# A change to a kernel

A Trainium2 kernel in raw Bass. Each change is traced through the code before it is run; then its result is given, and at the end why.

## The inputs

From the reference program:

~~~python
kernel_name = 'mk_macaron_d1_jaxref_r4_932f1e'
_drawn_inputs = setup_inputs
def setup_inputs(seed: int=0):
    np.random.seed(seed)
    _w = jnp.asarray
    def _L0_attn_setup():
        import jax, jax.numpy as jnp
        from jax import lax
        import numpy as np
        INPUT_DIM, STATE_DIM, CONV_K, EXPAND = (256, 16, 4, 2)
        INNER = INPUT_DIM * EXPAND
        BATCH, SEQ = (2, 512)
        key = jax.random.key(seed)
        ks = jax.random.split(key, 6)
        x = jax.random.normal(ks[0], (BATCH, SEQ, INPUT_DIM), jnp.float32)
        W_in = jax.random.normal(ks[1], (2 * INNER, INPUT_DIM), jnp.float32) * 0.02
        conv_w = jax.random.normal(ks[2], (INNER, 1, CONV_K), jnp.float32) * 0.1
        conv_b = jnp.zeros((INNER,), jnp.float32)
        A_log = jax.random.normal(ks[3], (INNER, STATE_DIM), jnp.float32)
        D = jnp.ones((INNER,), jnp.float32)
        W_out = jax.random.normal(ks[4], (INPUT_DIM, INNER), jnp.float32) * 0.02
        return {'x': x, 'W_in': W_in, 'conv_w': conv_w, 'conv_b': conv_b, 'A_log': A_log, 'D': D, 'W_out': W_out}
    _L0_attn_in = _L0_attn_setup()
    def _L0_ffn_setup():
        import jax, jax.numpy as jnp
        import numpy as np
        SINKHORN_ITERS = 8
        TEMPERATURE = 1.0
        EPS = 1e-06
        def sinkhorn(t):
            t = jnp.log(jnp.clip(t, EPS)) / TEMPERATURE
            for _ in range(SINKHORN_ITERS):
                t = t - jax.nn.logsumexp(t, axis=-2, keepdims=True)
                t = t - jax.nn.logsumexp(t, axis=-1, keepdims=True)
            return jnp.exp(t)
        key = jax.random.key(seed)
        k1, k2, k3 = jax.random.split(key, 3)
        B, N, D, E = (4, 1024, 256, 8)
        x = jax.random.normal(k1, (B, N, D), dtype=jnp.float32)
        gate_w = jax.random.normal(k2, (D, E), dtype=jnp.float32) * D ** (-0.5)
        experts = jax.random.normal(k3, (E, D, D), dtype=jnp.float32) * D ** (-0.5)
        return {'x': x, 'gate_w': gate_w, 'experts': experts}
    _L0_ffn_in = _L0_ffn_setup()
    _d = {'L0_attn_x': _L0_attn_in['x'], 'L0_attn_W_in': _L0_attn_in['W_in'], 'L0_attn_conv_w': _L0_attn_in['conv_w'], 'L0_attn_conv_b': _L0_attn_in['conv_b'], 'L0_attn_A_log': _L0_attn_in['A_log'], 'L0_attn_D': _L0_attn_in['D'], 'L0_attn_W_out': _L0_attn_in['W_out'], 'L0_ffn_gate_w': _L0_ffn_in['gate_w'], 'L0_ffn_experts': _L0_ffn_in['experts']}
    _x0 = _d['L0_attn_x']
    _d['L0_attn_x'] = jax.random.normal(jax.random.fold_in(jax.random.key(seed), 1), (8, 2048, 256), dtype=_x0.dtype)
    del _x0
    return _d
def setup_inputs(seed=0):
    import zlib
    import numpy as np
    out = dict(_drawn_inputs(seed))
    spreads = {'L0_attn_conv_b': (0.0, 0.1), 'L0_attn_D': (1.0, 0.592)}
    factors = {'L0_attn_A_log': 7.58}
    for name, (base, spread) in spreads.items():
        noise = np.random.default_rng([zlib.crc32(name.encode()), seed]).standard_normal(out[name].shape)
        drawn = base * np.exp(spread * noise) if base else spread * noise
        out[name] = jnp.asarray(drawn.astype(out[name].dtype))
    for name, factor in factors.items():
        out[name] = (out[name] * factor).astype(out[name].dtype)
    return out
~~~

## The kernel

This version passes the check below. Parts that the changes do not touch are left out, as marked.

~~~python
from contextlib import ExitStack
import numpy as np
import concourse.bass as bass
from concourse import mybir
ALU = mybir.AluOpType
ACT = mybir.ActivationFunctionType
F32 = mybir.dt.float32
BF16 = mybir.dt.bfloat16
I32 = mybir.dt.int32
U32 = mybir.dt.uint32
AX = mybir.AxisListType
P = 128
NB = 8
NT = 2048
D = 256
KD = D // P
T = NT // P
# ... lines 18 to 36 left out
def constants(nc, g, w, ctx):
    def sb(name, shape, dt=F32):
        return ctx.enter_context(nc.sbuf_tensor(name, shape, dt))
# ... lines 40 to 47 left out
    g.w_out = sb("w_out", [P, J, D])
# ... lines 49 to 58 left out
    with ExitStack() as c2:
        zrow = c2.enter_context(nc.sbuf_tensor("zero_row", [E, D], F32))
# ... lines 61 to 66 left out
        def _(pool):
# ... lines 68 to 73 left out
            for out, pattern, base, mult in (
# ... lines 75 to 78 left out
            ):
                nc.gpsimd.iota(out, pattern, base=base, channel_multiplier=mult,
# ... lines 81 to 90 left out
        def _(act):
            act.wait_ge(a_loaded, 16)
            flat = g.neg_a[:].rearrange("p j n -> p (j n)")
            nc.scalar.activation(flat, flat, ACT.Exp).then_inc(a_exp, 1)
            act.wait_ge(a_exp, 1)
            nc.scalar.mul(flat, flat, -1.0)
def route(nc, g, x, tag):
    x_in = x.rearrange("b (p t) d -> b p t d", t=T)
    xn_out = g.normed.rearrange("(b p t) d -> b p t d", p=P, t=T)
    with ExitStack() as ctx:
        held = nc.snapshot_sems()
        rows = ctx.enter_context(nc.sbuf_tensor(f"gate_rows_{tag}", [P, NT // 2], F32))
        with ExitStack() as c1:
            gates_stage(nc, g, x_in, xn_out, rows, tag, c1)
# ... lines 105 to 108 left out
def gates_stage(nc, g, x_in, xn_out, rows, tag, ctx):
    def sb(name, shape, dt=F32):
        return ctx.enter_context(nc.sbuf_tensor(f"{name}_{tag}", shape, dt))
    def sem(name):
        return nc.alloc_semaphore(f"{name}_{tag}")
# ... lines 114 to 119 left out
    rows_ = [sb(f"rows{u}", [P, T, D]) for u in range(U)]
    stats = [sb(f"stats{u}", [P, T, 6]) for u in range(2)]
    moments = [sb(f"moments{u}", [P, T, 2]) for u in range(2)]
    std = [sb(f"std{u}", [P, T]) for u in range(2)]
    shift = [sb(f"shift{u}", [P, T]) for u in range(2)]
    rstd = sb("rstd", [P, T, NB])
    eps = sb("eps", [P, 1])
# ... lines 127 to 149 left out
        sem(n) for n in ("own_made", "probs_ready", "sums_ready", "gates_done", "rows_turned"))
# ... lines 151 to 153 left out
    eps_set, summed, wide_set, stats_done, moments_done, std_done, rstd_done, shift_done = (
        sem(n) for n in ("eps_set", "gate_summed", "wide_gate_set", "stats_done", "moments_done", "std_done", "rstd_done",
                         "shift_done"))
    normed, turns_done, logits_done, rows_copied, logits_turned, scaled = (
        sem(n) for n in ("normed", "turns_done", "logits_done", "logit_rows_copied", "logits_turned", "logits_scaled"))
# ... lines 159 to 169 left out
    def _(sp):
        for i in range(PARTS):
            sp.dma_start(rows_[0][:, i * TP:(i + 1) * TP, :], x_in[0][:, i * TP:(i + 1) * TP, :]).then_inc(first_in[i], 16)
        for b in range(1, U):
            sp.dma_start(rows_[b][:], x_in[b]).then_inc(row_in[b], 16)
# ... lines 175 to 181 left out
        for b in range(NB):
            sp.wait_ge(normed, (b + 1) * T)
            sp.dma_start(xn_out[b], rows_[b % U][:]).then_inc(row_out[b % U], 16)
            if b >= 1 and b - 1 + U < NB:
                sp.wait_ge(row_out[(b - 1) % U], ((b - 1) // U + 1) * 16)
                sp.dma_start(rows_[(b - 1) % U][:], x_in[b - 1 + U]).then_inc(row_in[(b - 1) % U], 16)
# ... lines 188 to 195 left out
    def _(dve):
# ... lines 197 to 201 left out
        def scales(b):
            dve.wait_ge(std_done, b + 1)
            nc.vector.reciprocal(rstd[:, :, b], std[b % 2][:]).then_inc(rstd_done, 1)
            dve.wait_ge(rstd_done, b + 1)
            nc.vector.scalar_tensor_tensor(shift[b % 2][:], moments[b % 2][:, :, 0], -1.0, rstd[:, :, b],
                                           ALU.mult, ALU.mult).then_inc(shift_done, 1)
        nc.vector.memset(eps[:], LN_EPS).then_inc(eps_set, 1)
# ... lines 209 to 214 left out
        for k in range(KD):
            nc.vector.scalar_tensor_tensor(wide[:, k, R - E:R], ps_turn[NB4 - 1][:, 0:E], -1.0 / D, g.gate_w[:, k, :],
                                           ALU.mult, ALU.add).then_inc(wide_set, 1)
        for b in range(NB):
            for t in range(T):
                if t == 0 or (b == 0 and t % TP == 0):
                    dve.wait_ge(*landed(b, t))
                if t == 0 and b >= 2:
                    dve.wait_ge(moments_done, (b - 1) * T)
                nc.vector.bn_stats(stats[b % 2][:, t, :], rows_[b % U][:, t, :]).then_inc(stats_done, 1)
                if b and t == TP:
                    scales(b - 1)
                if t % 4 == 3:
                    copy(b, t // 4 * 2)
            dve.wait_ge(stats_done, (b + 1) * T)
# ... lines 230 to 232 left out
            for t in range(T):
                nc.vector.bn_aggr(moments[b % 2][:, t, :], stats[b % 2][:, t, :]).then_inc(moments_done, 1)
        scales(NB - 1)
# ... lines 236 to 239 left out
        scale = rstd[:].rearrange("p t b -> p (t b)")
        half = T * NB // 2
        for h in range(2):
            s = slice(h * half, (h + 1) * half)
            dve.wait_ge(logits_turned, (h + 1) * T // 2)
            nc.vector.tensor_tensor(flat[:, s, :], ps_turn[h][:].rearrange("p (q e) -> p q e", e=E),
                                    scale[:, s].unsqueeze(2).to_broadcast([P, half, E]), ALU.mult).then_inc(scaled, 1)
# ... lines 247 to 249 left out
        def scale_of_experts(h, i):
# ... lines 251 to 253 left out
            nc.vector.tensor_tensor(expert_scale[h][:].rearrange("q b e -> q (b e)"), inverse[h][:],
                                    own[:].rearrange("q b e -> q (b e)"), ALU.mult).then_inc(expert_done[h], 1)
        def sums_of_tokens(h, i):
            part = slice(h * HB, (h + 1) * HB)
            dve.wait_ge(scale_spread[h], i + 1)
            nc.vector.tensor_tensor(scaled_p[:, :, part, :].rearrange("p t b e -> p t (b e)"),
                                    probs[:, :, part, :].rearrange("p t b e -> p t (b e)"),
                                    ps_scale[h].unsqueeze(1).to_broadcast([P, T, HB * E]), ALU.mult
# ... lines 262 to 264 left out
        def scale_of_tokens(h, i):
            part = slice(h * HB, (h + 1) * HB)
# ... lines 267 to 281 left out
        for k in range(2):
            half = slice(k * T // 2, (k + 1) * T // 2)
            nc.vector.tensor_tensor(gates[:, :, k, :, :], scaled_p[:, half, :, :],
                                    r[:, half, :].unsqueeze(3).to_broadcast([P, T // 2, NB, E]), ALU.mult
# ... lines 286 to 289 left out
    def _(act):
# ... lines 291 to 295 left out
        def deviation(b):
            act.wait_ge(moments_done, (b + 1) * T)
            nc.scalar.activation(std[b % 2][:], moments[b % 2][:, :, 1], ACT.Sqrt, bias=eps[:, 0:1]).then_inc(std_done, 1)
        def normalise(b, t):
            if t == 0:
                act.wait_ge(shift_done, b + 1)
                act.wait_ge(turns_done, (b + 1) * G2)
            nc.scalar.activation(rows_[b % U][:, t, :], rows_[b % U][:, t, :], ACT.Identity,
                                 bias=shift[b % 2][:, t:t + 1], scale=rstd[:, t, b:b + 1]).then_inc(normed, 1)
        act.wait_ge(eps_set, 1)
        for b in range(NB):
            for i in range(1, G2, 2):
                copy(b, i)
                if b and i == 1:
                    deviation(b - 1)
# ... lines 311 to 313 left out
        deviation(NB - 1)
# ... lines 315 to 384 left out
def top_stage(nc, g, rows, tag, ctx):
    def sb(name, shape, dt=F32):
        return ctx.enter_context(nc.sbuf_tensor(f"{name}_{tag}", shape, dt))
    def sem(name):
        return nc.alloc_semaphore(f"{name}_{tag}")
# ... lines 390 to 401 left out
        sem(n) for n in ("half_turned", "half_copied", "mirrored", "merge_step"))
# ... lines 403 to 406 left out
        sem(n) for n in ("maxed", "indexed", "replaced", "idx_converted", "slots_turned",
                         "tokens_copied", "gates_copied2"))
# ... lines 409 to 419 left out
    def _(dve):
        for k in range(M // 8):
            s = slice(8 * k, 8 * k + 8)
# ... lines 423 to 448 left out
        def index_shift(ab, eq, gp, one, two, filler):
            after(ab, gp)
            a = step_of(nc.vector.tensor_tensor(one, buf_gap, buf_above, ALU.mult))
            after(eq, gp)
            b = step_of(nc.vector.scalar_tensor_tensor(two, buf_gap, 0.0, buf_equal, ALU.min, ALU.mult))
# ... lines 454 to 461 left out
        ab = step_of(nc.vector.tensor_tensor(buf_above, yv, xv, ALU.is_gt))
        eq = step_of(nc.vector.tensor_tensor(buf_equal, yv, xv, ALU.is_equal))
        after(moved_i)
        gp = step_of(nc.vector.tensor_tensor(buf_gap, yi, xi, ALU.subtract))
        high = step_of(nc.vector.tensor_tensor(merged_v[0][:], xv, yv, ALU.max))
        shift, _ = index_shift(ab, eq, gp, swap[:], other[:], lambda: 0)
        after(shift)
# ... lines 469 to 474 left out
        ab = step_of(nc.vector.tensor_tensor(pairs(above, 0), pairs(merged_v[0], 1), pairs(merged_v[0], 0), ALU.is_gt))
        for n in range(1, M.bit_length()):
# ... lines 477 to 481 left out
            eq = step_of(nc.vector.tensor_tensor(buf_equal, pairs(v, 1), pairs(v, 0), ALU.is_equal))
            after(high_i, low_i)
            gp = step_of(nc.vector.tensor_tensor(buf_gap, pairs(i, 1), pairs(i, 0), ALU.subtract))
            high = step_of(nc.vector.tensor_tensor(pairs(v2, 0), pairs(v, 0), pairs(v, 1), ALU.max))
            shift, low = index_shift(ab, eq, gp, one, two, lambda: step_of(
                nc.vector.tensor_tensor(pairs(v2, 1), pairs(v, 0), pairs(v, 1), ALU.min)))
            if d > 1:
                after(high, low)
                d = d // 2
                ab = step_of(nc.vector.tensor_tensor(pairs(above, 0), pairs(v2, 1), pairs(v2, 0), ALU.is_gt))
                d = M >> n
            after(shift)
# ... lines 494 to 504 left out
    def _(act):
        act.wait_ge(moved, 2)
        nc.scalar.mul(g.slot_gate[:].rearrange("p b (e h) -> p (b e) h", h=NH),
# ... lines 508 to 537 left out
def split_tokens(nc, g, dve, k):
# ... lines 539 to 551 left out
    nc.vector.tensor_tensor(by_half, by_half, g.rank_of[:].unsqueeze(1).unsqueeze(3).to_broadcast([P, R, NH, T]), ALU.mult
# ... lines 553 to 569 left out
def rank_tokens(nc, g, dve, k):
    dve.wait_ge(k.part_used, R * NH)
    for half in range(2):
        rows = slice(half * (R // 2), (half + 1) * (R // 2))
        ranks = k.ps[half][:].rearrange("p (r t) -> p r t", t=T)
        nc.vector.scalar_tensor_tensor(k.key[:, rows, :], ranks, float(E),
                                       g.expert_of[:, rows].unsqueeze(2).to_broadcast([P, R // 2, T]), ALU.mult, ALU.add
                                       ).then_inc(k.key_step, 1)
    for half in range(2):
        rows = slice(half * (R // 2), (half + 1) * (R // 2))
        ranks = k.ps[half][:].rearrange("p (r t) -> p r t", t=T)
        dve.wait_ge(k.key_step, half + 1)
        nc.vector.scalar_tensor_tensor(k.key[:, rows, :], ranks, 0.0, k.key[:, rows, :], ALU.is_gt, ALU.mult
# ... lines 583 to 587 left out
def mixer(nc, g, x, ctx):
    def sb(name, shape, dt=F32):
        return ctx.enter_context(nc.sbuf_tensor(name, shape, dt))
    def sem(name):
        return nc.alloc_semaphore(name)
    def ps(name):
        return ctx.enter_context(nc.psum_tensor(name, [P, CH], F32))
    TH = T // 2
    NF, NC = 3, 4
    NS, NX, NY, NOUT = 6, 3, 2, 2
# ... lines 598 to 604 left out
    JOIN = (BACK + TH + 1, BACK + T + 1)
    STATS = (27, 36)
# ... lines 607 to 611 left out
    STEP = {9: 1, 27: 2, 43: 3, 59: 4}
    SQUARE = 12
    SCALE = (29, 38)
    TURN = {31: (0, 1), 33: (2, 3), 37: (4, 5), 39: (6, 7)}
    TURNED = {36: (0, 1), 41: (2, 3), 43: (4, 5), 45: (6, 7)}
    state = [sb(f"state{i}", [P, NT]) for i in range(NF + NC)]
    conv_in = sb("conv_in", [P, KC - 1 + NT])
    tap = sb("tap", [P, J * KC, P])
    xc = [sb(f"xc{i}", [P, NT]) for i in range(J)]
    res = [sb(f"res{i}", [P, NT]) for i in range(2)]
    delta = [sb(f"delta{i}", [P, NT]) for i in range(2)]
    drive = [sb(f"drive{i}", [P, NT]) for i in range(2)]
    x1 = sb("x1", [P, T, D])
    x1t = sb("x1t", [P, KD, NT])
    rows_out = [sb(f"rows_out{i}", [P, 2, D]) for i in range(NOUT)]
    END = NB - 1
    END_PUT = {55: (0, 1, 2), 57: (3, 4), 59: (5, 6), 61: (7,)}
    END_COPY = {59: (0, 1), 61: (2,), 62: (3,), 63: (4, 5, 6, 7)}
    END_ADD = {61: 0, 63: 1}
    picked = [sb(f"picked{i}", [P, D]) for i in range(NX)]
    picked_t = [sb(f"picked_t{i}", [P, KD, P]) for i in range(2)]
    routed = [sb(f"routed{i}", [P, D]) for i in range(NY)]
    expert = [sb(f"expert{i}", [P, KD, D]) for i in range(2)]
    slot_now = sb("slot_now", [P, SL], I32)
    gate_now = sb("gate_now", [P, SL])
    row_now = sb("row_now", [P, T], I32)
    stats = sb("m_stats", [P, T, 6])
# ... lines 639 to 644 stand in the diff
    ps_proj = [ps(f"ps_proj{i}") for i in range(2)]
    def out_bank(r, last):
        return ps_rows[1 - r % 2 if last else 1]
    ps_rows = [ps(f"ps_rows{i}") for i in range(2)]
    decay_ready = sem("decay_ready")
    state_ready = sem("state_ready")
    pair_added = [sem(f"pair_added{i}") for i in range(NC)]
    pair_used, sum_opened, sum_begun = sem("pair_used"), sem("sum_opened"), sem("sum_begun")
    setup = sem("m_setup")
    ssm_done, ssm_copied, conv_done, conv_copied = (sem(n) for n in ("ssm_done", "ssm_copied", "conv_done", "conv_copied"))
    res_done, res_copied, res_gated, xc_done, soft_step, soft_done, drive_done = (
        sem(n) for n in ("res_done", "res_copied", "res_gated", "xc_done", "soft_step", "soft_done", "drive_done"))
    step_added = [sem(f"step_added{i}") for i in range(2)]
    gated, y_done, out_done, out_copied = (sem(n) for n in ("gated", "y_done", "out_done", "out_copied"))
    now_set, rows_set = sem("now_set"), sem("rows_set")
    picked_in = [sem(f"picked_in{i}") for i in range(NX)]
    pick_turned, pick_copied, expert_done, routed_scaled = (
        sem(n) for n in ("pick_turned", "pick_copied", "expert_done", "routed_scaled"))
    expert_in = [sem(f"expert_in{i}") for i in range(2)]
    early_expert_in, x1_joined, early_step = sem("early_expert_in"), sem("x1_joined"), sem("early_step_added")
    early_x_in = [sem(f"early_x_in{i}") for i in range(2)]
    early_pick_in = [sem(f"early_pick_in{i}") for i in range(SL // 2)]
    early_back_in = [sem(f"early_back_in{i}") for i in range(T // 2)]
    early_normed = [sem(n) for n in ("early_normed_act", "early_normed_dve")]
    early_copied = [sem(n) for n in ("early_copied_act", "early_copied_dve")]
    routed_out = [sem(f"routed_out{i}") for i in range(NY)]
    back_in = [sem(f"back_in{i}") for i in range(2)]
    x_in = [sem(f"m_x_in{i}") for i in range(2)]
    x1_stored = [sem(f"x1_stored{i}") for i in range(2)]
# ... lines 674 to 679 stand in the diff
    x_v = x.rearrange("b (p t) d -> b p t d", t=T)
    x2_v = g.x2.rearrange("b (p t) d -> b p t d", t=T)
    routed_v = g.routed[0].rearrange("(m e) d -> e m d", e=E)
    G2 = T // 2
    def early(first, s):
        return state[first + s // TH][:, s % TH * D:(s % TH + 1) * D]
    def early_expert(e):
        return xc[e // 4][:, e % 4 * KD * D:(e % 4 + 1) * KD * D].rearrange("p (k d) -> p k d", k=KD)
    table = RankTable(ints=[drive[1][:, i * P:(i + 1) * P].bitcast(I32) for i in range(2)],
                      floats=[drive[1][:, (2 + i) * P:(3 + i) * P] for i in range(2)],
                      at_tile=res[0][:, 0:NT // 2].bitcast(BF16).rearrange("p (q t) -> p q t", t=T),
                      at_part=[res[1][:, i * CH:(i + 1) * CH].bitcast(BF16).rearrange("p (q n) -> p q n", n=P) for i in range(4)],
                      key=drive[0][:, 0:R * T].rearrange("p (r t) -> p r t", t=T),
                      won=drive[0][:, R * T:R * T + NB * T].rearrange("p (b t) -> p b t", t=T),
                      ps=ps_proj, sem=sem, tag="head")
    PICKED, ROUTED, BROUGHT, NORMED = 0, 2, 4, 0
    ON_ACT = T - 4
    AHEAD = 6
    GROUP = (0, 0, 1, 2, 3, 4, 6)
    none = g.ones[0:1, :].bitcast(BF16)
    GO = G2 // 1
    x1_half = [x1[:, i * TH:(i + 1) * TH, :].rearrange("p t d -> p (t d)") for i in range(2)]
    xc_now = [x1_half[1], xc[3][:], xc[2][:], xc[3][:]]
    y_now = [xc[0][:], res[1][:], xc[2][:], xc[1][:]]
    gate_of = [res[0], res[1], res[0], xc[1]]
    WHEN = {
        ("ssm", 3): (27, 33, 33, 34),
# ... lines 707 to 748 left out
    def end_rows(k):
        if k < G2:
            return x1[:, 2 * k:2 * k + 2, :].rearrange("p t d -> p (t d)")
        r = k - G2
        return delta[r // 4][:, r % 4 * 2 * D:(r % 4 + 1) * 2 * D]
# ... lines 754 to 774 left out
    def _(sp):
# ... lines 776 to 786 left out
        def store_x1(nb):
            for i in range(2):
                sp.wait_ge(x_in[i], nb * 16)
                sp.dma_start(x2_v[bass.ds(nb, 1), :, i * TH:(i + 1) * TH, :].rearrange("a p t d -> p (a t) d"),
                             x1[:, i * TH:(i + 1) * TH, :]).then_inc(x1_stored[i], 16)
        def body(b, first, more, last):
# ... lines 793 to 805 left out
            if more:
                for i in range(2):
                    sp.wait_ge(x_in[i], (b + 1) * 16)
# ... lines 809 to 813 left out
        for i in range(2):
            sp.dma_start(x1[:, i * TH:(i + 1) * TH, :], x_v[0, :, i * TH:(i + 1) * TH, :]).then_inc(early_x_in[i], 16)
# ... lines 816 to 819 left out
        for i in range(2):
            sp.wait_ge(x1_joined, (i + 1) * TH)
            sp.dma_start(x2_v[0, :, i * TH:(i + 1) * TH, :], x1[:, i * TH:(i + 1) * TH, :]).then_inc(x1_stored[i], 16)
        batches(sp, body)
        for i in range(NOUT):
            sp.wait_ge(x2_added[i], (NB - 1) * 16 * (GO // NOUT))
        sp.wait_ge(end_out, 4 * 16)
    @block.gpsimd
    def _(pool):
# ... lines 829 to 837 left out
        def bring_back(nb, t):
# ... lines 839 to 844 left out
            if t == TH:
                pool.wait_ge(y_done, count((nb - 1) * J + 1))
                pool.sem_inc(g.passed_pool, 1)
            nc.gpsimd.indirect_dma_start(
                out=x1[:, t, :], out_offset=None, in_=g.routed[0],
                in_offset=bass.IndirectOffsetOnAxis(ap=row_now[:, t:t + 1].bitcast(U32), axis=0)
            ).then_inc(back_in[t // TH], 16)
        def add_x(nb, i):
            pool.wait_ge(back_in[i], nb * 16 * TH)
            pool.sem_inc(g.passed_pool, 1)
            nc.gpsimd.dma_start(out=x1[:, i * TH:(i + 1) * TH, :],
                                in_=x_v[bass.ds(nb, 1), :, i * TH:(i + 1) * TH, :].rearrange("a p t d -> p (a t) d"),
                                accum_op=ALU.add).then_inc(x_in[i], 16)
        def add_result(b, i):
            if i == 0:
                for half in range(2):
                    pool.wait_ge(x1_stored[half], (b + 1) * 16)
            pool.wait_ge(out_copied, b * G2 + (i + 1) * 1)
            pool.sem_inc(g.passed_pool, 1)
            nc.gpsimd.dma_start(out=x2_v[bass.ds(b, 1), :, 2 * i:2 * i + 2, :].rearrange("a p t d -> p (a t) d"),
                                in_=rows_out[i % NOUT][:], accum_op=ALU.add).then_inc(x2_added[i % NOUT], 16)
        def add_first_units(i):
# ... lines 867 to 870 left out
            nc.gpsimd.dma_start(out=x2_v[END, :, i * TH:(i + 1) * TH, :], in_=x1[:, i * TH:(i + 1) * TH, :],
                                accum_op=ALU.add).then_inc(end_added[i], 16)
        def add_last_unit(i):
# ... lines 874 to 876 left out
            nc.gpsimd.dma_start(out=x2_v[END, :, 4 * i:4 * i + 4, :],
                                in_=delta[i // 2][:, i % 2 * 4 * D:(i % 2 + 1) * 4 * D].rearrange("p (t d) -> p t d", t=4),
# ... lines 879 to 918 left out
        for s in range(SL):
            nc.gpsimd.indirect_dma_start(
                out=early(PICKED, s), out_offset=None, in_=g.normed,
                in_offset=bass.IndirectOffsetOnAxis(ap=g.slot_token[:, 0, s:s + 1].bitcast(U32), axis=0)
            ).then_inc(early_pick_in[s // 2], 16)
        for i in range(NY):
            pool.wait_ge(routed_out[i], 16 * (SL // NY))
        pool.wait_ge(table.ranked, 1)
        pool.sem_inc(g.passed_pool, 1)
        for t in range(T):
            nc.gpsimd.indirect_dma_start(
                out=early(BROUGHT, t), out_offset=None, in_=g.routed[0],
                in_offset=bass.IndirectOffsetOnAxis(ap=g.token_row[:, 0, t:t + 1].bitcast(U32), axis=0)
            ).then_inc(early_back_in[t // 2], 16)
        batches(pool, body)
        for i in range(4):
            add_last_unit(i)
    @block.vector
    def _(dve):
        def set_slots(nb):
            for i in range(NX):
                dve.wait_ge(picked_in[i], (nb - 1) * 16 * len(range(i, SL, NX)))
            nc.vector.tensor_copy(slot_now[:], g.slot_token[:, bass.ds(nb, 1), :].rearrange("p a s -> p (a s)")).then_inc(now_set, 1)
            dve.wait_ge(routed_scaled, nb * SL)
            nc.vector.tensor_copy(gate_now[:], g.slot_gate[:, bass.ds(nb, 1), :].rearrange("p a s -> p (a s)")).then_inc(now_set, 1)
        def set_rows(nb):
# ... lines 945 to 965 stand in the diff
            if not last:
                dve.wait_ge(pair_used, sums_taken(b, (j + 1) * (N // 2) - 1))
            dve.wait_ge(res_gated, u + 1)
            if not last:
                nc.vector.tensor_tensor(gate_of[j][:], ps_states[:], gate_of[j][:], ALU.mult).then_inc(gated, C)
            for c in range(C if last else 0):
                dve.wait_ge(end_summed, c + 1)
                s = slice(c * CH, (c + 1) * CH)
                nc.vector.tensor_tensor(gate_of[j][:, s], ps_sum[c][:], gate_of[j][:, s], ALU.mult).then_inc(gated, 1)
        def combine(b, j):
            u = b * J + j
            dve.wait_ge(gated, (u + 1) * C)
            if j == 0:
                dve.wait_ge(out_done, b * G2)
            nc.vector.scalar_tensor_tensor(y_now[j], gate_of[j][:], g.skip[:, j:j + 1], xc_now[j], ALU.add, ALU.mult
                                           ).then_inc(y_done, 1)
        def finish(b, q):
            if q == GATE[J - 1]:
                gate(b, J - 1)
            if q == COMBINE[J - 1]:
                combine(b, J - 1)
        def body(b, first, more, last):
            if not last:
                set_rows(b + 1)
            for j in range(J):
                for n in range(N):
                    q = j * N + n
                    if n == 0:
                        dve.wait_ge(drive_done, b * J + j + 1)
                    dve.wait_ge(decay_ready, b * J * N + q + 1)
                    nc.vector.tensor_tensor_scan(state[held(q)][:], state[held(q)][:], drive[j % 2][:], 0.0,
                                                 ALU.mult, ALU.add).then_inc(state_ready, 1)
                    if not first:
                        finish(b - 1, q)
                    if j and n == GATE[j - 1]:
                        gate(b, j - 1)
                    if j and n == COMBINE[j - 1]:
                        combine(b, j - 1)
                    if last:
                        continue
# ... lines 1006 to 1016 stand in the diff
        for i in range(table.GROUPS):
            spread_parts(nc, g, dve, table, i)
        rank_tokens(nc, g, dve, table)
        dve.wait_ge(table.ranked, 1)
        nc.vector.memset(conv_in[:, 0:KC - 1], 0.0).then_inc(setup, 1)
        nc.vector.memset(eps[:], LN_EPS).then_inc(setup, 1)
        for j in range(J):
            for k in range(KC):
                nc.vector.tensor_scalar(tap[:, j * KC + k, :], g.ident[:], g.conv_w[:, j, k:k + 1], None, ALU.mult
                                        ).then_inc(setup, 1)
        def join(p):
            i = 2 * p // TH
            if 2 * p % TH == 0:
                dve.wait_ge(early_x_in[i], 16)
            dve.wait_ge(early_back_in[p], 2 * 16)
            rows = x1[:, 2 * p:2 * p + 2, :].rearrange("p t d -> p (t d)")
            at = 2 * p % TH * D
            nc.vector.tensor_tensor(rows, rows, state[BROUGHT + i][:, at:at + 2 * D], ALU.add).then_inc(x1_joined, 2)
        def measure_pair(p):
            dve.wait_ge(x1_joined, 2 * p + 2)
            for t in (2 * p, 2 * p + 1):
                nc.vector.bn_stats(stats[:, t, :], x1[:, t, :]).then_inc(stats_done, 1)
        def copy_early(i):
            dve.wait_ge(x1_turned, i + 1)
            nc.vector.tensor_copy(x1t[:].rearrange("p k (n t) -> p t k n", t=T)[:, 2 * i:2 * i + 2],
                                  ps_rows[i % 2][:].rearrange("p (t k n) -> p t k n", t=2, k=KD)).then_inc(early_copied[1], 1)
        for p in range(G2):
# ... lines 1044 to 1057 stand in the diff
                                    ).then_inc(early_normed[1], 1)
        copy_early(5)
        copy_early(7)
        set_slots(1)
        dve.wait_ge(soft_done, 1)
        nc.vector.tensor_tensor(delta[0][:], delta[0][:], xc_now[0], ALU.add).then_inc(early_step, 1)
        batches(dve, body)
        for q in range(COMBINE[J - 1] + 1):
            finish(NB - 1, q)
    @block.scalar
    def _(act):
        def read_bank(nb, s):
            act.wait_ge(pick_turned, nb * SL + min(s + 1, SL))
            act.wait_ge(expert_done, nb * SL + s)
            if s < SL:
                nc.scalar.copy(picked_t[s % 2][:].rearrange("p k n -> p (k n)"), ps_rows[0][:, 0:KD * P]
                               ).then_inc(pick_copied, 1)
            if s == 1:
                act.wait_ge(now_set, nb * 2)
            if s:
# ... lines 1078 to 1089 stand in the diff
                act.wait_ge(shift_done, 2 * nb + t // TH + 1)
                act.wait_ge(x1_stored[t // TH], (nb + 1) * 16)
            nc.scalar.activation(x1[:, t, :], x1[:, t, :], ACT.Identity, bias=shift[:, t:t + 1], scale=rstd[:, t:t + 1]
                                 ).then_inc(normed, 1)
        def copy_turned(nb, i):
            act.wait_ge(x1_turned, nb * G2 + i + 1)
            nc.scalar.copy(x1t[:].rearrange("p k (n t) -> p t k n", t=T)[:, 2 * i:2 * i + 2],
                           ps_rows[i % 2][:].rearrange("p (t k n) -> p t k n", t=2, k=KD)).then_inc(x1t_copied, 1)
        def copy_ssm(b, j, c):
            u = b * J + j
            act.wait_ge(ssm_done, u * C + c + 1)
            if c == 0:
                act.wait_ge(conv_done, u * C)
            nc.scalar.copy(conv_in[:, KC - 1 + c * CH:KC - 1 + (c + 1) * CH], ps_proj[c % 2][:]).then_inc(ssm_copied, 1)
        def copy_conv(b, j, c):
            u = b * J + j
            act.wait_ge(conv_done, u * C + c + 1)
            if c == 0:
                act.wait_ge(decay_ready, count((u - 1) * N))
            nc.scalar.copy(delta[j % 2][:, c * CH:(c + 1) * CH], ps_proj[c % 2][:]).then_inc(conv_copied, 1)
        def copy_out(b, r, last):
            act.wait_ge(out_done, b * G2 + r + 1)
            if r % 1 == 0:
                act.wait_ge(x2_added[r // 1 % NOUT], (b * (GO // NOUT) + r // 1 // NOUT) * 16)
            nc.scalar.copy(rows_out[r // 1 % NOUT][:, r % 1 * 2:r % 1 * 2 + 2, :].rearrange("p t d -> p (t d)"),
                           out_bank(r, last)[:]).then_inc(out_copied, 1)
        def copy_end(k):
# ... lines 1117 to 1136 left out
        def activate(b, j):
# ... lines 1138 to 1147 left out
            nc.scalar.activation(xc_now[j], delta[j % 2][:], ACT.Silu, bias=g.conv_b[:, j:j + 1]).then_inc(xc_done, 1)
        def soft_exp(b, j):
            u = b * J + j
            act.wait_ge(xc_done, u)
            nc.scalar.activation(delta[j % 2][:], xc_now[j], ACT.Exp, scale=-1.0).then_inc(soft_step, 1)
        def soft_log(b, j):
            u = b * J + j
            act.wait_ge(soft_step, u + 1)
            nc.scalar.activation(delta[j % 2][:], delta[j % 2][:], ACT.Ln, bias=1.0).then_inc(soft_done, 1)
        def square(b, j):
# ... lines 1158 to 1160 left out
            nc.scalar.activation(drive[j % 2][:], xc_now[j], ACT.Square).then_inc(drive_done, 1)
        def decay(b, q, first):
# ... lines 1163 to 1167 left out
                act.wait_ge(*pair_read(b, before // 2) if before >= 0 else pair_read(b - 1, (before + J * N) // 2))
            elif before >= 0:
                act.wait_ge(*pair_landed(b, before // 2))
            elif not first:
                act.wait_ge(*pair_landed(b - 1, (before + J * N) // 2))
            nc.scalar.activation(state[held(q)][:], delta[j % 2][:], ACT.Exp, scale=g.neg_a[:, j, n:n + 1]
                                 ).then_inc(decay_ready, 1)
        def both_tables():
            nc.scalar.preload_act_table_set("natural_log_exp_and_others")
        def body(b, first, more, last):
            for j in range(J):
                for n in range(N):
                    q = j * N + n
                    if not first or q >= AHEAD:
                        decay(b, q, first)
                    if last:
                        for k in END_COPY.get(q, ()):
                            copy_end(k)
                    if n == BEGIN[j] and (j or not first):
                        begin_sum(b, j)
                    for chunk in projections(b, q, last):
                        {"ssm": copy_ssm, "conv": copy_conv, "res": copy_res}[chunk[0]](*chunk[1:])
                    for r in range(G2):
                        if not first and q == COPY_OUT[r]:
                            copy_out(b - 1, r, False)
                    item = at_slot(q, READ, SL + 1, first, more, last)
                    if item:
# ... lines 1195 to 1201 stand in the diff
                                    normalise(b + 1, i * TH + t)
                        for i in TURNED.get(q, ()):
                            copy_turned(b + 1, i)
                    gates, unit = SILU.get(q, ((), None))
                    for gated_unit in gates:
                        gate_res(b, gated_unit)
                    if unit and not (last and unit == J):
                        activate(b + unit // J, unit % J)
                    if q in SILU:
                        both_tables()
                    for step, at in ((soft_exp, 1), (soft_log, 2)):
                        unit = SILU.get(q - at, ((), None))[1]
                        if unit and not (last and unit == J):
                            step(b + unit // J, unit % J)
                    if n == SQUARE and not (last and j == J - 1):
                        square(*((b, j + 1) if j < J - 1 else (b + 1, 0)))
        for s in range(SL + 1):
            if s < SL:
                act.wait_ge(pick_turned, s + 1)
                act.wait_ge(expert_done, count(s - 1))
                nc.scalar.copy(picked_t[s % 2][:].rearrange("p k n -> p (k n)"), ps_sum[s % 2][:, 0:KD * P]
                               ).then_inc(pick_copied, 1)
            if s:
                act.wait_ge(expert_done, s)
                nc.scalar.activation(early(ROUTED, s - 1), ps_sum[2 + (s - 1) % 2][:, 0:D], ACT.Identity,
                                     scale=g.slot_gate[:, 0, s - 1:s]).then_inc(routed_scaled, 1)
        act.wait_ge(setup, 2 + J * KC)
        both_tables()
        def normalise_early(t):
            nc.scalar.activation(early(NORMED, t), x1[:, t, :], ACT.Identity, bias=shift[:, t:t + 1], scale=rstd[:, t:t + 1]
                                 ).then_inc(early_normed[0], 1)
        def copy_early(i):
# ... lines 1234 to 1246 stand in the diff
        copy_early(4)
        copy_early(6)
        def chunk_read(branch, _, unit, c):
            {"ssm": copy_ssm, "conv": copy_conv, "res": copy_res}[branch](0, unit, c)
        last_conv = opening.index(("conv", 1, 0, C - 1))
        for branch, _, unit, c in opening[:last_conv + 1]:
            if branch == "conv":
                if c == 0:
                    act.wait_ge(x1_turned, G2)
                    act.wait_ge(x1_stored[1], 16)
                act.wait_ge(conv_done, c + 1)
                nc.scalar.activation(xc_now[0][:, c * CH:(c + 1) * CH], ps_proj[c % 2][:], ACT.Silu, bias=g.conv_b[:, 0:1]
                                     ).then_inc(conv_copied, 1)
            else:
                copy_ssm(0, unit, c)
        act.wait_ge(conv_copied, C)
        both_tables()
        rest = opening[last_conv + 1:]
        soft_exp(0, 0)
        chunk_read(*rest[0])
        soft_log(0, 0)
        chunk_read(*rest[1])
        square(0, 0)
        for q in range(AHEAD):
            decay(0, q, True)
            for chunk in rest[2 + GROUP[q]:2 + GROUP[q + 1]]:
# ... lines 1273 to 1279 left out
    def _(pe):
        def fill_bank(nb, s):
# ... lines 1282 to 1286 left out
            if s:
                e = (s - 1) // NH
                pe.wait_ge(expert_in[e % 2], ((nb - 1) * (E // 2) + e // 2 + 1) * 16)
                for k in range(KD):
                    mm = nc.tensor.matmul(ps_rows[0][:, CH - D:CH], picked_t[(s - 1) % 2][:, k, :], expert[e % 2][:, k, :],
# ... lines 1292 to 1299 left out
        def turn_x1(nb, i):
# ... lines 1301 to 1307 left out
            for t in (2 * i, 2 * i + 1):
                for k in range(KD):
                    c = (t % 2) * KD + k
                    mm = nc.tensor.transpose(ps_rows[i % 2][:, c * P:(c + 1) * P], x1[:, t, k * P:(k + 1) * P], g.ident[:])
# ... lines 1312 to 1341 left out
        def project_end(k):
# ... lines 1343 to 1350 left out
            for t in (2 * r, 2 * r + 1):
                for j in units:
                    mm = nc.tensor.matmul(ps_rows[1 - k % 2][:, (t % 2) * D:(t % 2 + 1) * D],
# ... lines 1354 to 1356 left out
        def project_out(b, r, last):
# ... lines 1358 to 1362 left out
            for t in (2 * r, 2 * r + 1):
                for j in range(J):
                    mm = nc.tensor.matmul(out_bank(r, last)[:, (t % 2) * D:(t % 2 + 1) * D],
# ... lines 1366 to 1418 left out
        for s in range(SL + 1):
# ... lines 1420 to 1425 left out
            if s:
# ... lines 1427 to 1431 left out
                for k in range(KD):
                    mm = nc.tensor.matmul(ps_sum[2 + (s - 1) % 2][:, 0:D], picked_t[(s - 1) % 2][:, k, :], early_expert(e)[:, k, :],
# ... lines 1434 to 1462 left out
def ffn(nc, g, x, out, ctx):
    def sb(name, shape, dt=F32):
        return ctx.enter_context(nc.sbuf_tensor(name, shape, dt))
    def sem(name):
        return ctx.enter_context(nc.semaphore(name))
    def ps(name):
        return ctx.enter_context(nc.psum_tensor(name, [P, CH], F32))
    NX = NY = NK = 8
# ... lines 1471 to 1473 left out
    expert = sb("f_expert", [P, E, KD, D])
    slot_now = [sb(f"f_slot_now{i}", [P, SL], I32) for i in range(2)]
    row_now = [sb(f"f_row_now{i}", [P, T], I32) for i in range(2)]
    picked = [sb(f"f_picked{i}", [P, D]) for i in range(NX)]
    picked_t = [sb(f"f_picked_t{i}", [P, KD, P]) for i in range(NT4)]
    routed = [sb(f"f_routed{i}", [P, D]) for i in range(NY)]
    back = [sb(f"f_back{i}", [P, D]) for i in range(NK)]
    total = [sb(f"f_total{i}", [P, T, D]) for i in range(2)]
# ... lines 1482 to 1487 left out
    x_in = [sem(f"f_x_in{i}") for i in range(2)]
    out_stored = [sem(f"f_out_stored{i}") for i in range(2)]
    turned, copied, product, scaled, added = (
        sem(n) for n in ("f_turned", "f_copied", "f_product", "f_scaled", "f_added"))
# ... lines 1492 to 1509 left out
    def _(sp):
        def load_x(b):
            sp.dma_start(total[b % 2][:], x_v[b]).then_inc(x_in[b % 2], 16)
# ... lines 1513 to 1559 left out
    def _(dve):
# ... lines 1561 to 1570 left out
        def turn(b):
            for s in range(SL):
# ... lines 1573 to 1586 left out
                if there(m):
                    if t == 0:
                        dve.wait_ge(x_in[m % 2], (m // 2 + 1) * 16)
# ... lines 1590 to 1598 left out
    def _(act):
        def slots(b):
            for s in range(SL):
                act.wait_ge(product, b * SL + s + 1)
                act.wait_ge(routed_out[s % NY], (b * (SL // NY) + s // NY) * 16)
                nc.scalar.activation(routed[s % NY][:], ps_out[s % NT4][:, 0:D], ACT.Identity,
                                     scale=g.slot_gate[:, bass.ds(b, 1), s:s + 1].rearrange("p a s -> p (a s)")).then_inc(scaled, 1)
# ... lines 1606 to 1609 left out
    def _(pe):
# ... lines 1611 to 1617 left out
        def apply_expert(b, s):
            pe.wait_ge(copied, b * SL + s + 1)
            pe.wait_ge(scaled, count(b * SL + s - NT4 + 1))
            for k in range(KD):
                mm = nc.tensor.matmul(ps_out[s % NT4][:, 0:D], picked_t[s % NT4][:, k, :], expert[:, s // NH, k, :],
# ... lines 1623 to 1653 left out
def kernel(L0_attn_x, L0_attn_W_in, L0_attn_conv_w, L0_attn_conv_b, L0_attn_A_log, L0_attn_D, L0_attn_W_out,
# ... lines 1655 to 1673 left out
    w.out = nc.dram_tensor("out", (NB, NT, D), F32, kind="ExternalOutput").ap()
    g.normed = nc.dram_tensor("normed_rows", (NB * NT, D), F32).ap()
    g.routed = [nc.dram_tensor(f"routed_rows{i}", (YR, D), F32).ap() for i in range(NB)]
    g.x2 = nc.dram_tensor("x2_rows", (NB, NT, D), F32).ap()
# ... lines 1678 to 1680 left out
~~~

## The check

Each version is built for the chip and then run in the instruction-level simulator with its race detector on. The run must end, and the outputs must be finite and agree with the reference within bounds. A version can fail by a data race, a semaphore race, a deadlock, NaN or inf, wrong values, a read of memory that it has not written, or a refusal by the build. The simulator fills memory that was never written with NaN and refuses most reads of bytes that still belong to an earlier tile. The race detector takes semaphore waits and drains, with what follows from them, as order. Queue order serves between TensorE's matmuls and transposes, except in the row-tile case below; on another engine it does not order a compute instruction's write after an earlier compute instruction's read, whatever the distance. It also counts as data races, when nothing orders them, two engines on one PSUM bank and 32-partition quadrant, reads included; two matmuls from different row tiles of one tiling mode into one bank and quadrant; and two Pool instructions in which different Q7 cores both read or both write the same 16 partitions, the cores being counted from each operand's start partition. A wait on an engine's compute instruction covers its earlier compute instructions. Most reads of SBUF or PSUM bytes last written under another tensor's name are refused, padding included.

## Change 1, to the kernel above

~~~diff
--- before.py
+++ after.py
@@ -639,6 +639,8 @@
     moments = sb("m_moments", [P, T, 2])
     rstd = sb("m_rstd", [P, T])
     shift = sb("m_shift", [P, T])
+    row_sum, neg_mean, spread_sum = stats[:, :, 0], moments[:, :, 0], moments[:, :, 1]
+    passed_row = [rows_out[i // 2][:, i % 2, :] for i in range(2 * NOUT)]
     eps = sb("m_eps", [P, 1])
     ps_states = ctx.enter_context(nc.psum_tensor("ps_states", [P, NT], F32))
     ps_sum = [ps_states[:, c * CH:(c + 1) * CH] for c in range(C)]
@@ -674,6 +676,7 @@
     stats_done, moments_done, log_done, rstd_done, shift_done, normed, x1_turned, x1t_copied = (
         sem(n) for n in ("m_stats_done", "m_moments_done", "m_log_var_done", "m_rstd_done", "m_shift_done",
                          "m_normed", "x1_turned", "x1t_copied"))
+    rows_summed, mean_done, spread_done = (sem(n) for n in ("m_rows_summed", "m_mean_done", "m_spread_done"))
     x2_added = [sem(f"x2_added{i}") for i in range(NOUT)]
     end_done, end_copied, end_summed, end_out = (sem(n) for n in ("end_done", "end_copied", "end_summed", "end_out"))
     end_added = [sem(f"end_added{i}") for i in range(2)]
@@ -945,21 +948,21 @@
             for i in range(2):
                 dve.wait_ge(back_in[i], (nb - 1) * 16 * TH)
             nc.vector.tensor_copy(row_now[:], g.token_row[:, bass.ds(nb, 1), :].rearrange("p a s -> p (a s)")).then_inc(rows_set, 1)
-        def measure(nb, t):
-            if t % TH == 0:
-                dve.wait_ge(x_in[t // TH], nb * 16)
-            nc.vector.bn_stats(stats[:, t, :], x1[:, t, :]).then_inc(stats_done, 1)
-        def aggregate(nb, i):
-            dve.wait_ge(stats_done, nb * T + (i + 1) * TH)
+        def aggregate_early(i):
+            dve.wait_ge(stats_done, (i + 1) * TH)
             dve.sem_inc(g.passed_dve, 1)
             for t in range(i * TH, (i + 1) * TH):
                 nc.vector.bn_aggr(moments[:, t, :], stats[:, t, :]).then_inc(moments_done, 1)
+        def scales_early(i):
+            half = slice(i * TH, (i + 1) * TH)
+            dve.wait_ge(rstd_done, i + 1)
+            dve.wait_ge(moments_done, (i + 1) * TH)
+            nc.vector.scalar_tensor_tensor(shift[:, half], moments[:, half, 0], -1.0, rstd[:, half], ALU.mult, ALU.mult
+                                           ).then_inc(shift_done, 1)
         def scales(nb, i):
             half = slice(i * TH, (i + 1) * TH)
             dve.wait_ge(rstd_done, 2 * nb + i + 1)
-            dve.wait_ge(moments_done, nb * T + (i + 1) * TH)
-            nc.vector.scalar_tensor_tensor(shift[:, half], moments[:, half, 0], -1.0, rstd[:, half], ALU.mult, ALU.mult
-                                           ).then_inc(shift_done, 1)
+            nc.vector.tensor_tensor(shift[:, half], neg_mean[:, half], rstd[:, half], ALU.mult).then_inc(shift_done, 1)
         def gate(b, j):
             u = b * J + j
             last = isinstance(b, int) and u == NB * J - 1
@@ -1006,11 +1009,6 @@
                     if more and q == SET:
                         set_slots(b + 2)
                     for i in range(2):
-                        for t in range(TH):
-                            if q == STATS[i] + t // 4:
-                                measure(b + 1, i * TH + t)
-                        if q == SCALE[i]:
-                            aggregate(b + 1, i)
                         if q == SCALE[i] + 2:
                             scales(b + 1, i)
         split_tokens(nc, g, dve, table)
@@ -1044,14 +1042,14 @@
             join(p)
             measure_pair(p)
             if p == G2 // 2 - 1:
-                aggregate(0, 0)
+                aggregate_early(0)
             if p == G2 // 2:
-                scales(0, 0)
+                scales_early(0)
             if p == G2 // 2 + 2:
                 copy_early(1)
-        aggregate(0, 1)
+        aggregate_early(1)
         copy_early(3)
-        scales(0, 1)
+        scales_early(1)
         dve.wait_ge(shift_done, 2)
         for t in range(ON_ACT, T):
             nc.vector.tensor_scalar(early(NORMED, t), x1[:, t, :], rstd[:, t:t + 1], shift[:, t:t + 1], ALU.mult, ALU.add
@@ -1078,12 +1076,39 @@
                 act.wait_ge(routed_out[(s - 1) % NY], (nb * (SL // NY) + (s - 1) // NY) * 16)
                 nc.scalar.activation(routed[(s - 1) % NY][:], ps_rows[0][:, CH - D:CH], ACT.Identity,
                                      scale=gate_now[:, s - 1:s]).then_inc(routed_scaled, 1)
+        def sum_row(nb, t):
+            if t % TH == 0:
+                act.wait_ge(x_in[t // TH], nb * 16)
+                for k in range(NOUT):
+                    act.wait_ge(x2_added[k], (nb - 1) * (GO // NOUT) * 16)
+            if t % TH >= 2 * NOUT:
+                act.wait_ge(rows_summed, (nb - 1) * T + t - 2 * NOUT + 1)
+            nc.scalar.activation(passed_row[t % (2 * NOUT)], x1[:, t, :], ACT.Identity, accum_out=row_sum[:, t:t + 1]
+                                 ).then_inc(rows_summed, 1)
+        def mean_of_rows(nb, i):
+            half = slice(i * TH, (i + 1) * TH)
+            act.wait_ge(rows_summed, (nb - 1) * T + (i + 1) * TH)
+            act.wait_ge(shift_done, 2 * nb + i - 1)
+            nc.scalar.mul(neg_mean[:, half], row_sum[:, half], -1.0 / D).then_inc(mean_done, 1)
+        def sum_spread(nb, t):
+            if t % TH == 0:
+                act.wait_ge(mean_done, 2 * (nb - 1) + t // TH + 1)
+            if t % TH >= 2 * NOUT:
+                act.wait_ge(spread_done, (nb - 1) * T + t - 2 * NOUT + 1)
+            nc.scalar.activation(passed_row[t % (2 * NOUT)], x1[:, t, :], ACT.Square, bias=neg_mean[:, t:t + 1],
+                                 accum_out=spread_sum[:, t:t + 1]).then_inc(spread_done, 1)
         def deviation(nb, i):
             half = slice(i * TH, (i + 1) * TH)
-            act.wait_ge(moments_done, nb * T + (i + 1) * TH)
+            act.wait_ge(spread_done, (nb - 1) * T + (i + 1) * TH)
             act.wait_ge(normed, count((nb - 2) * T + (i + 1) * TH))
+            nc.scalar.activation(rstd[:, half], spread_sum[:, half], ACT.Ln, bias=eps[:, 0:1], scale=1.0 / D).then_inc(log_done, 1)
+            act.wait_ge(log_done, 2 * nb + i + 1)
+            nc.scalar.activation(rstd[:, half], rstd[:, half], ACT.Exp, scale=-0.5).then_inc(rstd_done, 1)
+        def deviation_early(i):
+            half = slice(i * TH, (i + 1) * TH)
+            act.wait_ge(moments_done, (i + 1) * TH)
             nc.scalar.activation(rstd[:, half], moments[:, half, 1], ACT.Ln, bias=eps[:, 0:1]).then_inc(log_done, 1)
-            act.wait_ge(log_done, 2 * nb + i + 1)
+            act.wait_ge(log_done, i + 1)
             nc.scalar.activation(rstd[:, half], rstd[:, half], ACT.Exp, scale=-0.5).then_inc(rstd_done, 1)
         def normalise(nb, t):
             if t % TH == 0:
@@ -1195,7 +1220,15 @@
                         read_bank(b + item[0], item[1])
                     if not last:
                         for i in range(2):
-                            if q == SCALE[i] + 3:
+                            for t in range(TH):
+                                if q == STATS[i] + t // 4:
+                                    sum_row(b + 1, i * TH + t)
+                            if q == STATS[i] + 2:
+                                mean_of_rows(b + 1, i)
+                            for t in range(TH):
+                                if q == STATS[i] + 2 + t // 4:
+                                    sum_spread(b + 1, i * TH + t)
+                            if q == STATS[i] + 3:
                                 deviation(b + 1, i)
                             for t in range(TH):
                                 if q == SCALE[i] + 4 + t // 4:
@@ -1234,13 +1267,13 @@
             act.wait_ge(x1_turned, i + 1)
             nc.scalar.copy(x1t[:].rearrange("p k (n t) -> p t k n", t=T)[:, 2 * i:2 * i + 2],
                            ps_rows[i % 2][:].rearrange("p (t k n) -> p t k n", t=2, k=KD)).then_inc(early_copied[0], 1)
-        deviation(0, 0)
+        deviation_early(0)
         act.wait_ge(shift_done, 1)
         for t in range(TH):
             normalise_early(t)
         copy_early(0)
         copy_early(2)
-        deviation(0, 1)
+        deviation_early(1)
         act.wait_ge(shift_done, 2)
         for t in range(TH, ON_ACT):
             normalise_early(t)
~~~

### Trace

1. The hunks in order.
 - Views are added: `row_sum` = `stats[:, :, 0]`, `neg_mean` and `spread_sum` = the two columns of `moments`, and `passed_row`, four [P, D] rows inside `rows_out`.
 - Three semaphores are added: `rows_summed`, `mean_done`, `spread_done`.
 - VectorE: `measure` goes, `aggregate` becomes `aggregate_early`, `scales` splits in two, and the body loses its statistics calls.
 - The opening calls are renamed to the early forms.
 - ScalarE: `sum_row`, `mean_of_rows`, `sum_spread`, a new `deviation` and `deviation_early` are added.
 - The ScalarE body calls the first four at q = `STATS[i]` to `STATS[i] + 3`, that is 27–30 and 36–39.

2. Operands. `passed_row[i]` is `rows_out[i // 2][:, i % 2, :]`, [P, D], matching `x1[:, t, :]`. `row_sum[:, t:t + 1]` is [P, 1] with stride 6, `neg_mean[:, t:t + 1]` [P, 1] with stride 2, all fp32 in SBUF. Scale, bias and an accumulator output are ordinary parts of an ACTIVATE, and the Trainium skill says that accumulator adds the fp32 results along the free dimension. No new bytes of SBUF or PSUM are taken. Three semaphores more cannot be totalled, since sections are left out.

3. Arithmetic. The row sum times `-1.0 / D` is -mean. `ACT.Square` with `bias=neg_mean` gives (x - mean)², whose sum is D·var. `ACT.Ln` with `scale=1.0 / D, bias=eps` gives ln(var + eps), and Exp at -0.5 gives rstd. `shift = neg_mean * rstd` has the sign of the old -1.0 product. The early path keeps a positive mean and its own -1.0, in `scales_early`. The formulas agree with the ones replaced.

4. Semaphore counts, nb = 1. First half: `rows_summed` goes 0 to 8, `mean_of_rows` waits for 8 and `shift_done` 1, which `scales_early(0)` supplies. `mean_done` becomes 1, which `sum_spread` awaits (2·0+0+1). `spread_done` goes to 8 and `deviation` waits for 8. `log_done` was 2 after the early part, becomes 3, and 2·1+0+1 = 3. `rstd_done` reaches 3, as `scales` asks. Second half: 16, 2, 16, 4, 4. For nb = 4, second half: rows 64, mean 8, spread 64, log 10, all met. The last trip, nb = 7, ends at 112, 14 and 112. No body with `last` calls them, as before.

5. Does `rows_out` as a dump collide with `add_result` DMAs? Each batch but the last raises `x2_added[k]` by 4·16 = 64. In body b, `sum_row(b + 1, 0)` waits for b·64 on both k, which covers every DMA of batches 0 to b-1, including b-1 whose rows are copied in this body. The count cannot be met by a later DMA, since `copy_out(b, ·)` comes only in the next body. At b = 0 the wait is 0 and no DMA has yet read. Closed by `act.wait_ge(x2_added[k], ...)`.

6. Could that wait hang? ScalarE must have issued all eight `copy_out(b - 1, r)` before q = 27, and Pool must reach `add_result(b - 1, 7)` without needing ScalarE beyond it. `COPY_OUT` and the Pool body are left out. The printed `TURN` begins at q = 31 and overwrites both `ps_rows` banks, one of them the out bank, so the copies must be over by about then. No printed line puts a copy after 27, but the point stays partly open.

7. Can `x_in` at ScalarE q = 27 hang? Formerly VectorE waited on it at its own q = 27, after `scan` 27. ScalarE has already issued `decay(27)`, so VectorE can scan through 27. The second half needs `y_done` of unit 0 (`pool.wait_ge(y_done, count((nb - 1) * J + 1))`), an event in j = 1, well before q = 36. No printed dependence reaches forward.

8. Rewrites within the four dump rows. `sum_row` t = 4 rewrites row 0 after waiting `rows_summed` ≥ 1; t = 7 waits for 4. `sum_spread` t = 0..3 follows `mean_of_rows`, which waited for all eight sums. Its t = 4 waits `spread_done` ≥ 1. The second half's `sum_row` follows `deviation(b + 1, 0)`, which waited for eight spreads. `copy_out` in the next body follows the wait for sixteen. All ordered by completion.

9. `stats` and `moments` reuse. At nb = 1 `row_sum` overwrites `bn_stats` output that `bn_aggr` read; ScalarE waited `moments_done` ≥ 16 in `deviation_early(1)`. At nb = 2 the earlier reader is `mean_of_rows(1, ·)`, covered by `mean_done`. `neg_mean` is read by VectorE in `scales(nb - 1, i)`; its completion is `shift_done` = 2(nb-1)+i+1 = 2nb+i-1, exactly what `mean_of_rows` awaits. `spread_sum` was last read by the previous Ln, covered by `log_done`.

10. Waits that left with `moments_done`. The old wait also ordered ScalarE's write of `rstd` after VectorE's earlier reads. For `scales(nb - 1, i)` the `shift_done` wait replaces it. For the early `tensor_scalar` on t = 12..15, completion goes through `early_normed[1]` to the transposes and back by `act.wait_ge(x1_turned, G2)`; TensorE's own wait is left out but any read of those rows needs it. VectorE's later rewrite of `shift` follows `rstd_done` 4, which lies behind the same chain. Readers of `shift` in `normalise(nb - 1)` are covered by `normed` in `deviation`.

11. `x1` itself. `sum_row` reads after `x_in[t // TH]` ≥ nb·16, the last write by `add_x`. `normalise` rewrites x1 in place on ScalarE after `spread_done` was awaited, so the reads have ended. Later `bring_back` writes come after the normalised rows are used, further down the chain. `passed_dve` loses increments; no printed line waits on it.

12. Activation tables. Identity is a cheap filler function by the Trainium skill's account, and a load is placed before an activation whose set is not active, so moving Ln to q = 30 costs time at most.

13. Weighing. Counts, arithmetic and reuse close. The riskiest new access is `sum_row` writing `rows_out` under the output DMAs, closed by the two `x2_added` waits. What remains is a possible hang if a hidden schedule copies output after q = 27. The forecast is a pass.

Verdict before the run: it passes the check (chance of passing: 80 in 100).

### Result

The version passed the check. It also gave the right result on a Trainium2 chip.

## Why change 1 passed

A near version was refused by the build:

~~~text
AssertionError: ran out of SBUF while allocating tensor m_passed_row (dt.float32[128, 256]); need 1024B, have 64B (base=229280, top=229344)
  line 1707, in kernel: program(nc, w, g)
  line 1677, in program: mixer(nc, g, w.x, c1)
  line 645, in mixer: passed_row = sb("m_passed_row", [P, D])
  line 590, in sb: return ctx.enter_context(nc.sbuf_tensor(name, shape, dt))
~~~

From that version to this one:

~~~diff
--- before.py
+++ after.py
@@ -640,8 +640,6 @@
     rstd = sb("m_rstd", [P, T])
     shift = sb("m_shift", [P, T])
-    row_sum = sb("m_row_sum", [P, T])
-    neg_mean = sb("m_neg_mean", [P, T])
-    spread_sum = sb("m_spread_sum", [P, T])
-    passed_row = sb("m_passed_row", [P, D])
+    row_sum, neg_mean, spread_sum = stats[:, :, 0], moments[:, :, 0], moments[:, :, 1]
+    passed_row = [rows_out[i // 2][:, i % 2, :] for i in range(2 * NOUT)]
     eps = sb("m_eps", [P, 1])
     ps_states = ctx.enter_context(nc.psum_tensor("ps_states", [P, NT], F32))
@@ -1082,5 +1080,9 @@
             if t % TH == 0:
                 act.wait_ge(x_in[t // TH], nb * 16)
-            nc.scalar.activation(passed_row[:], x1[:, t, :], ACT.Identity, accum_out=row_sum[:, t:t + 1]
+                for k in range(NOUT):
+                    act.wait_ge(x2_added[k], (nb - 1) * (GO // NOUT) * 16)
+            if t % TH >= 2 * NOUT:
+                act.wait_ge(rows_summed, (nb - 1) * T + t - 2 * NOUT + 1)
+            nc.scalar.activation(passed_row[t % (2 * NOUT)], x1[:, t, :], ACT.Identity, accum_out=row_sum[:, t:t + 1]
                                  ).then_inc(rows_summed, 1)
         def mean_of_rows(nb, i):
@@ -1092,5 +1094,7 @@
             if t % TH == 0:
                 act.wait_ge(mean_done, 2 * (nb - 1) + t // TH + 1)
-            nc.scalar.activation(passed_row[:], x1[:, t, :], ACT.Square, bias=neg_mean[:, t:t + 1],
+            if t % TH >= 2 * NOUT:
+                act.wait_ge(spread_done, (nb - 1) * T + t - 2 * NOUT + 1)
+            nc.scalar.activation(passed_row[t % (2 * NOUT)], x1[:, t, :], ACT.Square, bias=neg_mean[:, t:t + 1],
                                  accum_out=spread_sum[:, t:t + 1]).then_inc(spread_done, 1)
         def deviation(nb, i):
~~~

The sums need somewhere to put full-width activation output that nobody reads. SBUF is almost full at that point, so a fresh row is the easiest way to break the change. The near version took one: `passed_row = sb("m_passed_row", [P, D])`, 256 fp32 values, 1024 B per partition. Its message reads "need 1024B, have 64B". Its three [P, T] statistics tiles, 64 B each, had already been allocated before that line.

This version allocates nothing there. `row_sum` is a view of `stats`, `neg_mean` and `spread_sum` are views of `moments`, and the dump is four 1024 B rows inside `rows_out`. That is the rule that decides the build, and it comes from the message.

Borrowing `rows_out` brings a second duty, because `add_result` reads it by DMA. `act.wait_ge(x2_added[k], (nb - 1) * (GO // NOUT) * 16)` asks 64·(nb - 1) of each semaphore. In body b, where nb = b + 1, that is every output DMA through batch b - 1. The waits on `rows_summed` and `spread_done` order the reuse of a row four instructions later, and `deviation` waits for all the spreads before the next output copy. A version without these waits was not run. For the reused `neg_mean`, `act.wait_ge(shift_done, 2 * nb + i - 1)` covers VectorE's earlier read.

The trace in hindsight. Steps 2 and 5 decided it: "No new bytes of SBUF or PSUM are taken", and the `x2_added` waits of 64b in body b. Steps 8 and 9 close the reuse of the dump rows and of the statistics views.

Step 6 rested on the left-out `COPY_OUT` and Pool body, step 7 on the left-out `COMBINE` for "well before q = 36", and step 10 on TensorE's left-out wait. Step 11's remark on `passed_dve` covers printed lines only. The passing run settles the possible hangs of steps 6 and 7, the unsummed semaphores of step 2 and the values; the chip run also gave the right result.

To carry over. When a change adds an activation whose full output is only a by-product, check first whether its target takes new SBUF. If it borrows an existing buffer, count the wait that covers every outstanding DMA read of that buffer and the wait before each reuse of a row.
